# A change to a kernel

A Trainium2 kernel in raw Bass. Each change is traced through the code before it is run; then its result is given, and at the end why.

## The inputs

From the reference program:

~~~python
kernel_name = 'mk_gnn_preln_d1_gnn_r8_69c336'
_drawn_inputs = setup_inputs
def setup_inputs(seed: int=0):
    np.random.seed(seed)
    _w = jnp.asarray
    def _rec_inputs():
        import jax
        import jax.numpy as jnp
        _gk = jax.random.key(seed)
        x = -0.0003713 + 1 * jax.random.normal(jax.random.fold_in(_gk, 1), (12500, 128), jnp.float32)
        _s = jax.random.randint(jax.random.fold_in(_gk, 2), (100000,), 0, 12500, jnp.int32)
        _d = jax.random.randint(jax.random.fold_in(_gk, 3), (100000,), 0, 12500, jnp.int32)
        _loop = jnp.arange(12500, dtype=jnp.int32)
        src = jnp.concatenate([_s, _d, _loop])
        dst = jnp.concatenate([_d, _s, _loop])
        _o = jnp.argsort(dst, stable=True)
        src = src[_o]
        dst = dst[_o]
        return (x, src, dst)
    x, src, dst = _rec_inputs()
    def _L0_gnn_setup():
        import jax, jax.numpy as jnp
        import numpy as np
        N = 12500
        E = 100000
        IN = 128
        OUT = 128
        def layer_norm(x, g, b, eps=1e-05):
            m = x.mean(-1, keepdims=True)
            v = jnp.mean((x - m) ** 2, axis=-1, keepdims=True)
            return (x - m) * jax.lax.rsqrt(v + eps) * g + b
        key = jax.random.key(seed)
        ks = jax.random.split(key, 8)
        s = 1.0 / np.sqrt(IN)
        x = jax.random.normal(ks[0], (N, IN), jnp.float32)
        edge_index = jax.random.randint(ks[1], (2, E), 0, N)
        batch = jnp.zeros((N,), jnp.int32)
        W1a = jax.random.normal(ks[2], (IN, IN), jnp.float32) * s
        W1b = jax.random.normal(ks[3], (IN, IN), jnp.float32) * s
        ln1_g = jnp.ones((IN,), jnp.float32)
        ln1_b = jnp.zeros((IN,), jnp.float32)
        ln2_g = jnp.ones((IN,), jnp.float32)
        ln2_b = jnp.zeros((IN,), jnp.float32)
        w = jnp.ones((IN,), jnp.float32)
        W2a = jax.random.normal(ks[4], (IN, 2 * IN), jnp.float32) * (1.0 / np.sqrt(2 * IN))
        W2b = jax.random.normal(ks[5], (OUT, IN), jnp.float32) * s
        return {'x': x, 'edge_index': edge_index, 'batch': batch, 'W1a': W1a, 'W1b': W1b, 'ln1_g': ln1_g, 'ln1_b': ln1_b, 'w': w, 'ln2_g': ln2_g, 'ln2_b': ln2_b, 'W2a': W2a, 'W2b': W2b}
    _L0_gnn_all = _L0_gnn_setup()
    _L0_gnn_in = {k: v for k, v in _L0_gnn_all.items() if k in ('W1a', 'W1b', 'ln1_g', 'ln1_b', 'w', 'ln2_g', 'ln2_b', 'W2a', 'W2b')}
    del _L0_gnn_all
    return {'x': x, 'src': src, 'dst': dst, 'L0_gnn_W1a': _L0_gnn_in['W1a'], 'L0_gnn_W1b': _L0_gnn_in['W1b'], 'L0_gnn_ln1_g': _L0_gnn_in['ln1_g'], 'L0_gnn_ln1_b': _L0_gnn_in['ln1_b'], 'L0_gnn_w': _L0_gnn_in['w'], 'L0_gnn_ln2_g': _L0_gnn_in['ln2_g'], 'L0_gnn_ln2_b': _L0_gnn_in['ln2_b'], 'L0_gnn_W2a': _L0_gnn_in['W2a'], 'L0_gnn_W2b': _L0_gnn_in['W2b']}
def setup_inputs(seed=0):
    import zlib
    import numpy as np
    out = dict(_drawn_inputs(seed))
    spreads = {'L0_gnn_ln1_g': (1.0, 0.2),
     'L0_gnn_ln1_b': (0.0, 0.1),
     'L0_gnn_w': (1.0, 0.2),
     'L0_gnn_ln2_g': (1.0, 0.2),
     'L0_gnn_ln2_b': (0.0, 0.1)}
    factors = {}
    for name, (base, spread) in spreads.items():
        noise = np.random.default_rng([zlib.crc32(name.encode()), seed]).standard_normal(out[name].shape)
        drawn = base * np.exp(spread * noise) if base else spread * noise
        out[name] = jnp.asarray(drawn.astype(out[name].dtype))
    for name, factor in factors.items():
        out[name] = (out[name] * factor).astype(out[name].dtype)
    return out
~~~

## The kernel

This version passes the check below. Parts that the changes do not touch are left out, as marked.

~~~python
import math
from contextlib import ExitStack
import concourse.bass as bass
from concourse import mybir
F32 = mybir.dt.float32
BF16 = mybir.dt.bfloat16
F16 = mybir.dt.float16
I32 = mybir.dt.int32
ALU = mybir.AluOpType
ACT = mybir.ActivationFunctionType
AX = mybir.AxisListType
ds = bass.ds
P = 128
EPS = 1e-5
BATCH = 7
DN = 14
DWIN = 12
DCOL = 128
STRIDE = 136
CH = 6
NCH = 6
NPRE = 6
RAWS = 71
WIN = 64
PER = DN + CH * NCH
TICKS = CH * NCH
HALF = TICKS // 2
WIDTH = 704
ROW = 386
def gnn_kernel(nc, x, src, dst, W1a, W1b, ln1_g, ln1_b, w, ln2_g, ln2_b, W2a, W2b, out):
    N, D = x.shape
    E, = src.shape
    NT = -(-N // P)
    NPAD = NT * P
    LAST = N - (NT - 1) * P
    ET = -(-E // P)
    EB = -(-ET // P)
    NB = NT // BATCH
    FULL = E // P
    TAIL = E - FULL * P
    PRE = NPRE * CH
    NP = (ET - PRE) // PER
    REST = ET - PRE - NP * PER
    NM = NPRE + NP * NCH
    NS = NM + -(-REST // CH)
# ... lines 46 to 56 stand in the diff
        if s < NM:
            return PRE + (s - NPRE) // NCH * PER + DN + (s - NPRE) % NCH * CH
        return PRE + NP * PER + (s - NM) * CH
# ... lines 60 to 63 left out
    def begins(r):
        return PRE + TICKS * r
    def raw_of(s, k):
        g, last = divmod(s - NPRE, NCH // 2)
# ... lines 68 to 104 left out
    after = {}
    for t in range(done[NP - 1], NT):
        after[t] = T_LAST + 5
# ... lines 108 to 114 left out
    before = [None] * NT
    for t in range(NT):
        turn[t] = lane[:t + 1].count(lane[t])
        before[t] = max((i for i in range(t) if lane[i] == lane[t]), default=None)
# ... lines 119 to 122 left out
    def sums_after(t):
        r = next((r for r in range(NP) if done[r + 1] > t), NP)
        if r < NP:
            return added["dense", r], r % 2, origin[r]
# ... lines 127 to 147 stand in the diff
        end = (b + 1) * BATCH * ROW // 2 - (NT * ROW // 2 - NT * D)
        return min(NB - 3, (end - 1) // (BATCH * D)) + 1 if end > 0 else 0
    def combine_tick(r):
        return begins(r + 1)
    table = nc.dram_tensor("messages", [NPAD, D], F32, kind="Internal").ap()
    with ExitStack() as ctx:
        def sb(name, shape, dt=F32):
            return ctx.enter_context(nc.sbuf_tensor(name, shape, dt))
        def sem(name):
            return ctx.enter_context(nc.semaphore(name))
        def part(whole, at, *shape):
            size = 1
            for n in shape:
                size *= n
            a = whole[:, at:at + size]
            names = "abc"[:len(shape)]
            return a.rearrange(f"p ({' '.join(names)}) -> p {' '.join(names)}", **dict(zip(names, shape)))
        TAB = NT * ROW // 2
        XOFF = TAB - NT * D
        mem = sb("mem", [P, TAB + NRAW * D])
        parts = mem[:, 0:TAB].bitcast(BF16).rearrange("p (t c) -> p t c", c=ROW)
        x_flat = mem[:, XOFF:TAB]
        x_all = part(mem, XOFF, NT, D)
# ... lines 171 to 187 stand in the diff
        xn, hn, hT, z1, aT, z2, fT, hid, res = (lane_buffers(i) for i in range(9))
        src_raw = part(gh, 0, EB, P).bitcast(I32)
        src_f = part(gh, EB * P, EB, P)
        dst_raw = part(nodes, 0, EB, P).bitcast(I32)
        dst_f = part(nodes, EB * P, EB, P)
        w_nat = part(nodes, 2 * EB * P, 5, P)
# ... lines 194 to 206 stand in the diff
        key = sb("key", [P, EB * P])
        key_low = idx[:, :].bitcast(F32)
        idx_dense = idx[:, PRE:PRE + NP * PER].rearrange("p (r k) -> p r k", k=PER)[:, :, 0:DN]
        low_dense = key_low[:, PRE:PRE + NP * PER].rearrange("p (r k) -> p r k", k=PER)[:, :, 0:DN]
        off_i = sb("off_i", [1, ND], I32)
        base_i = sb("base_i", [1, NP + NS], I32)
# ... lines 213 to 219 stand in the diff
        ones = sb("ones", [P, P])
        iota_r = sb("iota_r", [P, NT * DWIN], F16)
        iota_l = sb("iota_l", [P, P], BF16)
# ... lines 223 to 250 left out
        ps = ctx.enter_context(nc.psum_tensor("ps", [P, 8, 512], F32))
        flat = ps[:, :, :].rearrange("p b c -> p (b c)")
        psT = [flat[:, 0:BATCH * P], flat[:, 1024:1024 + BATCH * P]]
        psR = [flat[:, 2048:2048 + BATCH * P], flat[:, 3072:3072 + BATCH * P]]
# ... lines 255 to 261 stand in the diff
        pEh, pEr, pD, pDc = (ps[:, 7, i * P:(i + 1) * P] for i in range(4))
        pDD = ps[:, 7, 2 * P:4 * P].rearrange("p (k n) -> p k n", k=2)
        src_pad, dst_pad, x_pad = sem("src_pad"), sem("dst_pad"), sem("x_pad")
        src_in, dst_in = sem("src_in"), sem("dst_in")
        w_in, vec_in = sem("w_in"), sem("vec_in")
        ident_zero, consts, iota_set, iota_cast = sem("ident_zero"), sem("consts"), sem("iota_set"), sem("iota_cast")
        src_cast, dst_cast = sem("src_cast"), sem("dst_cast")
# ... lines 269 to 275 stand in the diff
        acc_zero = sem("acc_zero")
        x_in = [sem("x_in0"), sem("x_in1")]
        m_stats, m_joined, m_var, m_std, m_rstd, m_norm = (sem(n) for n in ("m_stats", "m_joined", "m_var", "m_std", "m_rstd", "m_norm"))
        m_h, m_hT, m_hTs, m_r, m_relu = (sem(n) for n in ("m_h", "m_hT", "m_hTs", "m_r", "m_relu"))
        r_out = [sem("r_out0"), sem("r_out1")]
        c_high, c_rest, c_mid, c_low = (sem(n) for n in ("c_high", "c_rest", "c_mid", "c_low"))
        r_set, built, taken, applied = sem("r_set"), sem("built"), sem("taken"), sem("applied")
        d_summed, spot_set, d_turned = sem("d_summed"), sem("spot_set"), sem("d_turned")
        got = [[sem(f"got{q}_{k}") for k in range(CH)] for q in range(4)]
        gathers_begun = sem("gathers_begun")
        hot_made, hot_ready, chunk_used = sem("hot_made"), sem("hot_ready"), sem("chunk_used")
        sums_set = sem("sums_set")
        xn_in = [sem(f"xn_in{i}") for i in range(4)]
        first_in, x_src_in = sem("first_in"), sem("x_src_in")
        e_var, e_std, e_rstd, e_norm, e_hs, e_turned, e_copied, e_made, e_msg = (
            sem(n) for n in ("e_var", "e_std", "e_rstd", "e_norm", "e_hs", "e_turned", "e_copied", "e_made", "e_msg"))
        u_h, u_hT, u_hTs = sem("u_h"), sem("u_hT"), sem("u_hTs")
        u_sums = sem("u_sums")
        u_raw, u_small, u_var, u_std, u_scale, u_z1, u_z1T, u_aT, u_y = (
            sem(n) for n in ("u_raw", "u_small", "u_var", "u_std", "u_scale", "u_z1", "u_z1T", "u_aT", "u_y"))
        u_var2, u_std2, u_scale2, u_z2, u_z2T, u_fT, u_hid, u_hids, u_o, u_res = (
            sem(n) for n in ("u_var2", "u_std2", "u_scale2", "u_z2", "u_z2T", "u_fT", "u_hid", "u_hids", "u_o", "u_res"))
        res_out = [sem(f"res_out{i}") for i in range(4)]
        g_idx, g_row, g_got, g_turned, g_copied, g_sum = (
            sem(n) for n in ("g_idx", "g_row", "g_got", "g_turned", "g_copied", "g_sum"))
# ... lines 301 to 303 left out
        block = ctx.enter_context(nc.Block())
        @block.sync
        def _(sp):
# ... lines 307 to 353 left out
            sp.wait_ge(x_in[1], 16 * (NB // 2 - 1))
            sp.wait_ge(x_pad, 1)
            sp.dma_start(x_all[:, NT - BATCH:NT - 1, :], x[(NT - BATCH) * P:(NT - 1) * P, :]
                         .rearrange("(t p) d -> p t d", p=P)).then_inc(x_in[1], 16)
            sp.dma_start(x_all[0:LAST, NT - 1, :], x[(NT - 1) * P:N, :]).then_inc(x_in[1], 16)
# ... lines 359 to 363 left out
            def load_tile(t, q, last=False):
                rows = LAST if last else P
                sp.dma_start(xn[q][0:rows, :], x[ds(t * P, rows), :]).then_inc(xn_in[q], 16)
            def store_tile(t, q, last=False):
                rows = LAST if last else P
                sp.wait_ge(u_res, t + 1)
                sp.dma_start(out[ds(t * P, rows), :], res[q][0:rows, :]).then_inc(res_out[q], 16)
            sp.wait_ge(flag_set, 1)
            flag = sp.value_load(flag_i[0:1, 0:1], min_val=0, max_val=1)
            with sp.If(flag == 0):
                load_tile(0, 0)
                load_tile(1, 1)
# ... lines 376 to 382 stand in the diff
                    store_tile(t, lane[t], last=t == NT - 1)
                    for i in range(t + 1, NT):
                        if before[i] == t:
                            load_tile(i, lane[i], last=i == NT - 1)
                for q in range(4):
                    sp.wait_ge(res_out[q], 16 * lane.count(q))
            with sp.Else():
                sp.dma_start(drow[:, :], dst[0:P].rearrange("(o e) -> o e", o=1)).then_inc(g_row, 16)
                with sp.Fori(1, FULL) as j:
                    sp.wait_ge(g_sum, j)
                    sp.dma_start(drow[:, :], dst[ds(j * P, P)].rearrange("(o e) -> o e", o=1)).then_inc(g_row, 16)
                sp.wait_ge(g_sum, FULL)
                sp.dma_start(drow[:, 0:TAIL], dst[FULL * P:E].rearrange("(o e) -> o e", o=1)).then_inc(g_row, 16)
# ... lines 396 to 407 left out
                for q in range(2):
                    sp.wait_ge(res_out[q], 16 * (NT // 2))
        @block.gpsimd
        def _(pool):
# ... lines 412 to 422 left out
            for g in range(NRAW):
                if g == NR0:
                    pool.wait_ge(idx_set, 1)
                index = idx_first[:, g % 2, g // 2:g // 2 + 1] if g < NR0 else idx[:, raw_tile(g):raw_tile(g) + 1]
# ... lines 427 to 434 stand in the diff
                    in_offset=bass.IndirectOffsetOnAxis(ap=index, axis=0))
            def gather_chunk(s):
                for k in range(chunk_tiles(s)):
                    if raw_of(s, k) is None:
                        at = chunk_first(s) + k
                        gather(s, k, idx[:, at:at + 1]).then_inc(got[s % 4][k], 16)
            for q in range(2):
                pool.wait_ge(r_out[q], 16 * (NB // 2))
# ... lines 443 to 464 left out
        def _(pe):
            pe.wait_ge(consts, 3)
            pe.wait_ge(src_cast, 1)
            def turn_edges(f, turned):
                for b in range(EB):
                    last = nc.tensor.transpose(flat[:, b * P:(b + 1) * P], f[:, b, :], ident[:, :])
# ... lines 471 to 473 left out
            for k in range(len(weights)):
                last = nc.tensor.transpose(flat[:, 2048 + k * P:2048 + (k + 1) * P], w_nat[:, k, :], ident[:, :])
# ... lines 476 to 478 left out
            def turn_h(i, q):
# ... lines 480 to 483 left out
                for k in range(BATCH):
                    last = nc.tensor.transpose(psT[q][:, k * P:(k + 1) * P], hb[:, q, k, :], ident[:, :])
                last.then_inc(m_hT, 1)
            def multiply_h(i, q):
# ... lines 488 to 491 left out
                for k in range(BATCH):
                    last = nc.tensor.matmul(psR[q][:, k * P:(k + 1) * P], hTb[:, q, k * P:(k + 1) * P], W1aT,
                                            start=True, stop=True)
                last.then_inc(m_r, 1)
# ... lines 496 to 502 left out
            pe.wait_ge(m_relu, NB)
# ... lines 504 to 506 left out
            by_period = key[0:1, PRE:PRE + NP * PER].rearrange("p (r k) -> p r k", k=PER)
            nc.tensor.matmul(ps[:, 6, 0:ND], ones[0:1, :], by_period[:, :, 0:DN], start=True, stop=True)
            nc.tensor.matmul(ps[:, 5, 0:NP * NCH], ones[0:1, :], by_period[:, :, DN:PER:CH], start=True, stop=True)
            nc.tensor.matmul(ps[:, 4, 0:NPRE], ones[0:1, :], key[0:1, 0:PRE:CH], start=True, stop=True)
# ... lines 511 to 517 stand in the diff
                pe.wait_ge(u_h, t + 1)
                if earlier is not None:
                    pe.wait_ge(u_res, earlier + 1)
                nc.tensor.transpose(pT[q], hn[q], ident[:, :]).then_inc(u_hT, 1)
# ... lines 522 to 542 left out
            def turn_raw(g):
                pe.wait_ge(e_hs, g + 1)
                if g >= 2:
                    pe.wait_ge(sums_set, added["dense", g // 2 - 1])
# ... lines 547 to 550 left out
            def begin_chunk(s):
                pe.wait_ge(hot_ready, s + 1)
                if s >= 2:
                    pe.wait_ge(sums_set, added["chunk", s - 2])
                nc.tensor.matmul(psC[s % 2], ones[:, :], hot_sum[:, s % 4, :], start=True, stop=True)
            def add_tile(s, k):
# ... lines 557 to 561 left out
                last = nc.tensor.matmul(psS[s % 2], gat[:, s % 4, k * D:(k + 1) * D], hot[:, s % 4, k, :],
                                        start=k == 0, stop=k == n - 1)
                if k == n - 1:
# ... lines 565 to 589 stand in the diff
                pe.wait_ge(spot_set, r + 1)
                pe.wait_ge(e_msg, min(2 * r + 2, NRAW))
                nc.tensor.matmul(pD, d_sum[:, 0:D], spot[:, :], start=True, stop=True)
                nc.tensor.matmul(pDc, d_sum[:, D:2 * D], spot[:, :], start=True, stop=True).then_inc(d_turned, 1)
            flag = pe.value_load(flag_i[0:1, 0:1], min_val=0, max_val=1)
            with pe.If(flag == 0):
                for p in range(TICKS_ALL):
# ... lines 597 to 601 left out
                    for t, o in nodes_at(p):
                        q = lane[t]
                        if o == 0:
                            if q > 1:
                                pe.wait_ge(taken, NBUILD)
                            turn_node_h(t, q, before[t])
                        if o == 1:
                            count, side, first = sums_after(t)
                            pe.wait_ge(sums_set, count)
                            at = t * P - first
# ... lines 612 to 621 left out
                            project(t, q)
                    g, o = divmod(p - PRE, HALF)
                    if 0 <= g < NRAW and o == 6:
# ... lines 625 to 632 stand in the diff
                    for r in range(NP):
                        if p == combine_tick(r) + 2:
                            place(r)
            with pe.Else():
                def turn_tile(j, first):
# ... lines 638 to 640 left out
                    nc.tensor.transpose(ps[:, 0, 0:P], gat[:, 0, 0:P], ident[:, :]).then_inc(g_turned, 1)
# ... lines 642 to 656 left out
        def _(act):
# ... lines 658 to 662 left out
            def normalise(i, q):
# ... lines 664 to 667 left out
                for k in range(BATCH):
                    t = b * BATCH + k
                    last = nc.scalar.activation(hb[:, q, k, :], x_flat[:, ds(t * D, D)], ACT.Relu,
                                                scale=rs_all[:, ds(t, 1)], bias=nm_all[:, ds(t, 1)])
# ... lines 672 to 706 left out
            def high_part(b):
                if covered(b):
                    act.wait_ge(c_low, covered(b))
                nc.scalar.copy(part_of(b, 0), messages(b)).then_inc(c_high, 1)
            def mid_part(b):
                act.wait_ge(c_rest, b + 1)
                nc.scalar.copy(part_of(b, 1), messages(b)).then_inc(c_mid, 1)
            def columns_of(batch):
                return nc.values_load_multi_w_load_instructions(
                    off_i[0:1, batch * DN:(batch + 1) * DN], engines=[mybir.EngineType.Activation],
                    min_val=0, max_val=STRIDE - DWIN, skip_runtime_bounds_check_because="the flag says that they are in range")[1]
# ... lines 718 to 731 stand in the diff
            def node_h(t, q, n):
                act.wait_ge(xn_in[q], 16 * n)
                nc.scalar.activation(hn[q], xn[q], ACT.Relu, scale=rs_all[:, ds(t, 1)],
                                     bias=nm_all[:, ds(t, 1)]).then_inc(u_h, 1)
            def keep_node_h(t, q, n):
                act.wait_ge(u_hT, t + 1)
                nc.scalar.copy(hT[q], pT[q]).then_inc(u_hTs, 1)
# ... lines 739 to 758 left out
            def raw_h(g):
                act.wait_ge(e_norm, g + 1)
                nc.scalar.activation(e_h[:, :], x_src[:, g, :], ACT.Relu,
                                     scale=e_sc[:, 1:2], bias=e_sc[:, 2:3]).then_inc(e_hs, 1)
            def raw_keep(g):
                act.wait_ge(e_turned, g + 1)
                nc.scalar.copy(e_hT[:, :], pEh).then_inc(e_copied, 1)
            def raw_relu(g):
                s = NPRE + g * (NCH // 2) + NCH // 2 - 1
                act.wait_ge(e_made, g + 1)
# ... lines 769 to 774 stand in the diff
            with act.If(flag == 0):
                for q in range(2):
                    act.wait_ge(r_out[q], 16 * (NB // 2))
                high_part(0)
                for p in range(TICKS_ALL):
# ... lines 780 to 786 stand in the diff
                        if o == 0:
                            keep_node_h(*at)
                        if o == 2:
                            std_sum(*at)
# ... lines 791 to 807 left out
                    if p in convert_at:
                        b = convert_at[p]
                        behind = b + 1 < NB and covered(b + 1) <= b
# ... lines 811 to 821 stand in the diff
                        act.wait_ge(c_low, NB)
            with act.Else():
                act.wait_ge(g_sum, ET)
# ... lines 825 to 829 left out
                        one_node(2 * i + q, q, i + 1)
        @block.vector
        def _(dve):
# ... lines 833 to 838 stand in the diff
            nc.vector.tensor_copy(src_f[:, :, :], src_raw[:, :, :]).then_inc(src_cast, 1)
            dve.wait_ge(src_turned, 1)
            nc.vector.tensor_copy(idx[:, :], flat[:, 0:EB * P]).then_inc(idx_set, 1)
# ... lines 842 to 847 left out
            nc.vector.tensor_copy(iota_r[:, :], iota_f[:, :]).then_inc(iota_cast, 1)
            def base_at(s):
                return ND + (s - NPRE if NPRE <= s < NM else NP * NCH + (s if s < NPRE else NPRE + s - NM))
            def find_keys():
                dve.wait_ge(dst_turned, 1)
                nc.vector.tensor_copy(key[:, :], flat[:, 0:EB * P]).then_inc(dst_set, 1)
                dve.wait_ge(idx_set, 1)
                nc.vector.tensor_scalar(parted, idx_dense, 7, None, ALU.arith_shift_right).then_inc(prep, 1)
# ... lines 856 to 858 left out
                nc.vector.tensor_copy(base_b[:, ND + NP * NCH:ND + NS], ps[:, 4, 0:NPRE + NS - NM]).then_inc(prep, 1)
                dve.wait_ge(prep, 2)
                by_period = key[:, PRE:PRE + NP * PER].rearrange("p (r k) -> p r k", k=PER)
                dense_b = base_b[:, 0:ND].rearrange("p (r j) -> p r j", j=DN)
                chunk_b = base_b[:, ND:ND + NP * NCH].rearrange("p (r c) -> p r c", c=NCH)
                nc.vector.tensor_tensor(off_b, dense_b, dense_b[:, :, 0:1].broadcast_to([P, NP, DN]),
                                        ALU.subtract).then_inc(prep, 1)
                dve.wait_ge(dst_set, 1)
                nc.vector.tensor_tensor(by_period[:, :, 0:DN], by_period[:, :, 0:DN], dense_b, ALU.subtract)
                for c in range(NCH):
                    a = DN + c * CH
                    nc.vector.tensor_tensor(by_period[:, :, a:a + CH], by_period[:, :, a:a + CH],
                                            chunk_b[:, :, c:c + 1].broadcast_to([P, NP, CH]), ALU.subtract)
# ... lines 872 to 879 stand in the diff
                                      base_b[0:1, ND + NP * NCH:ND + NP * NCH + NPRE])
                nc.vector.tensor_scalar(rel[:, ND + NP * NCH + NPRE:ND + NS], base_b[0:1, ND + NP * NCH + NPRE:ND + NS],
                                        shift_o[:, NP:NP + 1], None, ALU.subtract)
                nc.vector.memset(bad[:, :], 0.0).then_inc(prep, 1)
# ... lines 884 to 922 stand in the diff
            def find_places():
                nc.vector.tensor_scalar(past, off_b, iota_p[:, 0:1], None, ALU.is_le).then_inc(pos_made, 1)
                dve.wait_ge(pos_made, 1)
                nc.vector.tensor_scalar(off_b[:, :, 0], off_b[:, :, DN - 1], float(DWIN), iota_p[:, 0:1],
                                        ALU.add, ALU.is_le).then_inc(pos_made, 1)
                nc.vector.tensor_reduce(pos[:, :], past, AX.X, ALU.add).then_inc(pos_made, 1)
                dve.wait_ge(pos_made, 3)
                nc.vector.scalar_tensor_tensor(out=pos[:, :], in0=off_b[:, :, 0], scalar=float(2 * P), in1=pos[:, :],
                                               op0=ALU.mult, op1=ALU.subtract).then_inc(pos_made, 1)
                dve.wait_ge(pos_made, 4)
                nc.vector.tensor_scalar(pos[:, :], pos[:, :], iota_p[:, 0:1], 1.0, ALU.add, ALU.add).then_inc(pos_made, 1)
# ... lines 934 to 937 left out
            def set_diagonals():
                dve.wait_ge(vec_in, 16 * len(vectors))
                dve.wait_ge(consts, 3)
                nc.vector.tensor_scalar(vec2[:, 0:1], vec[:, 2:3], 1.0, None, ALU.add).then_inc(vec_set, 1)
# ... lines 942 to 945 left out
            def spreads(i, q, extra=0):
                b = 2 * i + q
                dve.wait_ge(x_in[q], 16 * (i + 1) + extra)
                for k in range(BATCH):
                    last = nc.vector.bn_stats(st1[:, q, k, :], x_flat[:, ds((b * BATCH + k) * D, D)])
# ... lines 951 to 1004 left out
            def rest_of(b):
                dve.wait_ge(c_high, b + 1)
                nc.vector.tensor_tensor(messages(b), messages(b), part_of(b, 0), ALU.subtract).then_inc(c_rest, 1)
            def low_part(b):
                dve.wait_ge(c_mid, b + 1)
                nc.vector.tensor_tensor(part_of(b, 2), messages(b), part_of(b, 1), ALU.subtract)
                nc.vector.memset(parts[:, b * BATCH:(b + 1) * BATCH, 3 * D:3 * D + 1], 1.0).then_inc(c_low, 1)
# ... lines 1012 to 1024 stand in the diff
                if s >= 4:
                    dve.wait_ge(chunk_used, s - 3)
                nc.vector.tensor_tensor(hot[:, s % 4, 0:n, :], win.unsqueeze(1).broadcast_to([P, n, WIN]),
                                        key[:, a:a + n].unsqueeze(2).broadcast_to([P, n, WIN]),
                                        ALU.is_equal).then_inc(hot_made, 1)
            def ready_counts(s):
                dve.wait_ge(hot_made, s + 1)
                nc.vector.tensor_reduce(hot_sum[:, s % 4, :], hot[:, s % 4, 0:chunk_tiles(s), :].rearrange("p k w -> p w k"),
                                        AX.X, ALU.add).then_inc(hot_ready, 1)
            def add_chunk(s):
                side, count, at = chunk_period(s) % 2, added["chunk", s], NP + base_at(s) - ND
                at = dve.value_load(base_i[0:1, at:at + 1], min_val=0, max_val=WIDTH - WIN)
                dve.wait_ge(chunk_used, s + 1)
                dve.wait_ge(sums_set, count - 1)
# ... lines 1039 to 1045 stand in the diff
                if r == 0:
                    dve.wait_ge(pos_made, 5)
                nc.vector.tensor_scalar(spot[:, :], iota_n[:, :], pos[:, r:r + 1], None,
                                        ALU.is_equal).then_inc(spot_set, 1)
            def add_dense(r):
                side, count = r % 2, added["dense", r]
                at = dve.value_load(base_i[0:1, r:r + 1], min_val=0, max_val=WIDTH - P)
                dve.wait_ge(d_turned, r + 1)
                dve.wait_ge(sums_set, count - 1)
                nc.vector.tensor_tensor(both[:, side, :, ds(at, P)], both[:, side, :, ds(at, P)], pDD,
                                        ALU.add).then_inc(sums_set, 1)
            def shift(r):
# ... lines 1058 to 1060 left out
                dve.wait_ge(sums_set, count)
                nc.vector.tensor_copy(both[:, 1 - side, :, 0:WIDTH - gone], both[:, side, :, gone:WIDTH]).then_inc(sums_set, 1)
                nc.vector.memset(both[:, 1 - side, :, WIDTH - gone:WIDTH], 0.0).then_inc(sums_set, 1)
# ... lines 1064 to 1086 left out
            def agg_norm(t, q, n):
# ... lines 1088 to 1090 left out
                nc.vector.tensor_scalar(z1[q], pSum[q], mv2[:, q, 0:1], small[:, q, 4:5],
                                        ALU.subtract, ALU.mult).then_inc(u_z1, 1)
# ... lines 1093 to 1097 left out
            def mix_norm(t, q, n):
# ... lines 1099 to 1102 left out
                nc.vector.tensor_scalar(z2[q], pY[q], mv3[:, q, 0:1], small[:, q, 6:7],
                                        ALU.subtract, ALU.mult).then_inc(u_z2, 1)
            def residual(t, q, n):
# ... lines 1106 to 1109 left out
                nc.vector.tensor_tensor(res[q], pOut[q], xn[q], ALU.add).then_inc(u_res, 1)
            dve.wait_ge(flag_set, 1)
            flag = dve.value_load(flag_i[0:1, 0:1], min_val=0, max_val=1)
            for q in range(2):
                dve.wait_ge(r_out[q], 16 * (NB // 2))
            dve.wait_ge(w_turned, 1)
            with dve.If(flag == 0):
# ... lines 1117 to 1125 stand in the diff
                        if p % CH == 0 and 0 < p // CH < NS:
                            add_chunk(p // CH - 1)
                        if p == END:
# ... lines 1129 to 1137 left out
                        for t, o in nodes_at(p):
                            at = t, lane[t], turn[t]
# ... lines 1140 to 1154 left out
                        if p % CH == 1 and p // CH + 2 < NS:
                            ready_hot(p // CH + 2)
                        if p % CH == 2 and p // CH + 2 < NS:
# ... lines 1158 to 1166 stand in the diff
                        if b and covered(b) < b:
                            low_part(b - 1)
                        if b + 1 == NB or covered(b + 1) > b:
                            low_part(b)
            with dve.Else():
# ... lines 1172 to 1175 left out
                def add_edges(j, n):
                    dve.wait_ge(g_row, 16 * (j + 1))
                    dve.wait_ge(g_turned, j + 1)
                    nc.vector.tensor_copy(gT[:, :], ps[:, 0, 0:P]).then_inc(g_copied, 1)
                    dve.drain()
                    with dve.Fori(0, n) as e:
                        at = dve.value_load(drow[0:1, ds(e, 1)], min_val=0, max_val=N - 1)
# ... lines 1183 to 1186 left out
                with dve.Fori(0, FULL) as j:
                    nc.vector.tensor_copy(idx_now[:, 0:1], idx[:, ds(j, 1)]).then_inc(g_idx, 1)
# ... lines 1189 to 1216 left out
~~~

## The check

Each version is built for the chip and then run in the instruction-level simulator with its race detector on. The run must end, and the outputs must be finite and agree with the reference within bounds. A version can fail by a data race, a semaphore race, a deadlock, NaN or inf, wrong values, a read of memory that it has not written, or a refusal by the build. The simulator fills memory that was never written with NaN and refuses most reads of bytes that still belong to an earlier tile.

## Change 1, to the kernel above

~~~diff
--- before.py
+++ after.py
@@ -46,11 +46,11 @@
     ND = NP * DN
     NRAW = min(RAWS, 2 * NP)
     NR0 = 10
-    HI = (NT + NT // 2 % 2 + 1) // 2 // 2 * 2
-    HIS = ((0, HI), (HI, NT))
+    HI = -(-NT // 3)
+    HIS = ((0, HI), (HI, 2 * HI), (2 * HI, NT))
     END = PRE + NP * TICKS + REST
     assert D == P and NT % BATCH == 0 and NB % 2 == 0 and 0 < REST and TAIL and EB * P >= ET
-    assert all((b - a) % 2 == 0 and (b - a) // 2 * DWIN <= 512 for a, b in HIS)
+    assert HI * DWIN <= 512
     def chunk_first(s):
         if s < NPRE:
             return s * CH
@@ -127,21 +127,18 @@
         s = next((s for s in range(NM, NS) if settled(chunk_first(s) + chunk_tiles(s)) > t), NS - 1)
         return added["chunk", s], NP % 2, origin[NP]
     def build_of(b):
-        return b // (2 * DN), b // DN % 2, b % DN
-    NBUILD = 2 * DN * NP
-    build_tick = {b: (PRE - 1) * b // DN for b in range(DN)}
-    for b in range(DN, NBUILD):
-        half, j = b // DN - 1, b % DN
-        build_tick[b] = PRE + HALF * half + 1 + int(1.2 * j)
-    build_at = {p: b for b, p in build_tick.items()}
+        return b // (3 * DN), b // DN % 3, b % DN
+    NBUILD = 3 * DN * NP
+    build_at = {}
+    for b in range(NBUILD):
+        r, h, j = build_of(b)
+        p = begins(r - 1) + 14 + TICKS // 3 * h + TICKS // 3 * j // DN
+        build_at[p] = build_at.get(p, []) + [b]
     def applies_at(p):
         r, o = (p - PRE) // TICKS, (p - PRE) % TICKS
-        if 0 <= r < NP and 2 <= o < HALF:
-            i, n = o - 2, HALF - 2
-            return r, range(HI * i // n, HI * (i + 1) // n)
-        if 0 <= r < NP and o >= HALF:
-            i, n = o - HALF, HALF
-            return r, range(HI + (NT - HI) * i // n, HI + (NT - HI) * (i + 1) // n)
+        if 0 <= r < NP and o >= 2:
+            i, n = o - 2, TICKS - 2
+            return r, range(NT * i // n, NT * (i + 1) // n)
         return r, range(0)
     convert_at = {(PRE - 1) * b // NB: b for b in range(NB)}
     def covered(b):
@@ -171,17 +168,18 @@
         x_src = part(mem, TAB, NRAW, D)
         acc_full = mem[:, 0:NPAD]
         cnt_full = mem[0:1, NPAD:2 * NPAD]
-        blocks = sb("blocks", [P, HI * STRIDE])
-        A = blocks[:, :].bitcast(BF16).rearrange("p (h i c) -> p h i c", h=2, c=STRIDE)
+        blocks = sb("blocks", [P, NT * STRIDE // 2])
+        A = blocks[:, :].bitcast(BF16).rearrange("p (i c) -> p i c", c=STRIDE)
         gh = sb("gh", [P, 4 * CH * (D + WIN)])
         gat = part(gh, 0, 4, CH * D)
         hot = part(gh, 4 * CH * D, 4, CH, WIN)
         nodes = sb("nodes", [P, 4 * WIDTH + 18 * D])
         both = nodes[:, 0:4 * WIDTH].rearrange("p (s k n) -> p s k n", s=2, k=2)
         acc, cnt = both[:, :, 0, :], both[0:1, :, 1, :]
-        ones_hot = sb("ones_hot", [P, HI * DWIN + DN * P // 2])
-        R = ones_hot[:, 0:HI * DWIN].bitcast(BF16).rearrange("p (q c) -> p q c", q=2)
-        low = ones_hot[:, HI * DWIN:HI * DWIN + DN * P // 2].bitcast(BF16).rearrange("p (j c) -> p j c", j=DN)
+        RW = 3 * HI * DWIN // 2
+        ones_hot = sb("ones_hot", [P, RW + DN * P // 2])
+        R = ones_hot[:, 0:RW].bitcast(BF16).rearrange("p (q c) -> p q c", q=3)
+        low = ones_hot[:, RW:RW + DN * P // 2].bitcast(BF16).rearrange("p (j c) -> p j c", j=DN)
         def lane_buffers(i):
             return [part(nodes, 4 * WIDTH + (2 * i + q) * D, D) for q in range(2)] + \
                 [part(blocks, (2 * i + q) * D, D) for q in range(2)]
@@ -194,13 +192,13 @@
         base_b = nodes[:, 2 * EB * P + 5 * P:2 * EB * P + 5 * P + ND + NS]
         hb = part(blocks, 0, 2, BATCH, D)
         hTb = part(blocks, 2 * BATCH * D, 2, BATCH * P)
-        RB = HI * STRIDE - 2 * BATCH * D
+        RB = NT * STRIDE // 2 - 2 * BATCH * D
         rb = part(blocks, RB, 2, BATCH * D)
         iota_f = blocks[:, RB:RB + NT * DWIN]
         parted = part(blocks, 4 * BATCH * D, NP, DN).bitcast(I32)
         off_b = part(blocks, 4 * BATCH * D + ND, NP, DN)
-        past = part(blocks, 4 * BATCH * D + 2 * ND, NP, DN)
-        assert 4 * BATCH * D + 3 * ND <= RB
+        past = part(ones_hot, ND + NS + 1, NP, DN)
+        assert 4 * BATCH * D + 2 * ND <= RB and 2 * ND + NS + 1 <= RW + DN * P // 2
         rel = ones_hot[0:1, 0:ND + NS]
         hot_sum = sb("hot_sum", [P, 4, WIN])
         idx = sb("idx", [P, EB * P], I32)
@@ -213,7 +211,7 @@
         shift_o = sb("shift_o", [1, NP + 1])
         idx_first = sb("idx_first", [P, 2, NR0 // 2], I32)
         idx_now = sb("idx_now", [P, 1], I32)
-        bad = sb("bad", [P, 16])
+        bad, limit, hit = (sb(n, [P, 16]) for n in ("bad", "limit", "hit"))
         flag_i = sb("flag_i", [1, 1], I32)
         pos = sb("pos", [P, NP])
         ident = sb("ident", [P, P])
@@ -255,7 +253,7 @@
         psS = [ps[:, q, 0:WIN] for q in range(2)]
         psC = [ps[:, q, WIN:2 * WIN] for q in range(2)]
         psSC = [ps[:, q, 0:2 * WIN].rearrange("p (k n) -> p k n", k=2) for q in range(2)]
-        psA = ps[:, 2:4, :]
+        psA = [ps[:, 2 + q, :] for q in range(2)]
         psD = ps[0:DCOL, 4, 0:3 * D + 1]
         pSum, pY, pOut, pT = ([ps[:, bank, a:a + P] for bank in (5, 6, 2, 3)] for a in (0, 128, 256, 384))
         pCnt = [ps[:, bank, 256:257] for bank in (5, 6, 2, 3)]
@@ -269,7 +267,7 @@
         src_turned, dst_turned = sem("src_turned"), sem("dst_turned")
         idx_set, dst_set = sem("idx_set"), sem("dst_set")
         base_sent, prep, pos_made, low_made = sem("base_sent"), sem("prep"), sem("pos_made"), sem("low_made")
-        a_zero = sem("a_zero")
+        a_zero, rest_zero = sem("a_zero"), sem("rest_zero")
         bad_set, bad_summed, flag_set = sem("bad_set"), sem("bad_summed"), sem("flag_set")
         w_turned, w_set = sem("w_turned"), sem("w_set")
         vec_set, diag_set = sem("vec_set"), sem("diag_set")
@@ -376,7 +374,7 @@
                 late = next(t for t in range(NT) if lane[t] > 1)
                 for t in range(NT):
                     if start[t] + 20 > start[late] and (t == 0 or start[t - 1] + 20 <= start[late]):
-                        sp.wait_ge(applied, 2 * NP)
+                        sp.wait_ge(applied, 3 * NP)
                         for i in range(late, NT):
                             if before[i] is None:
                                 load_tile(i, lane[i], last=i == NT - 1)
@@ -427,8 +425,6 @@
                 nc.gpsimd.indirect_dma_start(
                     out=x_src[:, g, :], out_offset=None, in_=x,
                     in_offset=bass.IndirectOffsetOnAxis(ap=index, axis=0)).then_inc(x_src_in, 16)
-            pool.wait_ge(m_r, NB)
-            nc.gpsimd.memset(blocks[:, 0:HI * STRIDE // 2], 0.0).then_inc(a_zero, 1)
             def gather(s, k, index):
                 return nc.gpsimd.indirect_dma_start(
                     out=gat[:, s % 4, k * D:(k + 1) * D], out_offset=None, in_=table,
@@ -511,7 +507,7 @@
             nc.tensor.matmul(ps[:, 4, NPRE:NPRE + NS - NM], ones[0:1, :], key[0:1, PRE + NP * PER:ET:CH],
                              start=True, stop=True).then_inc(base_sent, 1)
             pe.wait_ge(bad_set, 1)
-            nc.tensor.matmul(ps[0:1, 7, 0:1], ones[:, 0:1], bad[:, 8:9], start=True, stop=True).then_inc(bad_summed, 1)
+            nc.tensor.matmul(ps[0:1, 7, 0:1], ones[:, 0:1], hit[:, 13:14], start=True, stop=True).then_inc(bad_summed, 1)
             pe.wait_ge(diag_set, 2)
             pe.wait_ge(flag_set, 1)
             def turn_node_h(t, q, earlier=None):
@@ -565,25 +561,23 @@
                     last.then_inc(chunk_used, 1)
             def build(b):
                 batch, h, j = build_of(b)
-                n = (HIS[h][1] - HIS[h][0]) // 2 * DWIN
+                n = (HIS[h][1] - HIS[h][0]) * DWIN
                 pe.wait_ge(r_set, b + 1)
-                if b:
-                    pe.wait_ge(taken, b)
-                for i in range(2):
-                    last = nc.tensor.matmul(psA[:, i, 0:n], low[:, j, :], R[:, b % 2, i * n:(i + 1) * n],
-                                            start=True, stop=True)
-                last.then_inc(built, 1)
+                if b >= 2:
+                    pe.wait_ge(taken, b - 1)
+                nc.tensor.matmul(psA[b % 2][:, 0:n], low[:, j, :], R[:, b % 3, 0:n],
+                                 start=True, stop=True).then_inc(built, 1)
             def apply(r, hi):
-                h = hi >= HI
-                if hi in (0, HI):
-                    pe.wait_ge(taken, 2 * DN * r + DN * (h + 1))
+                h = hi // HI
+                if hi % HI == 0:
+                    pe.wait_ge(taken, 3 * DN * r + DN * (h + 1))
                 if hi == 0 and r:
                     pe.wait_ge(d_summed, r)
                 if r == 0 and hi % BATCH == 0:
                     pe.wait_ge(c_low, hi // BATCH + 1)
-                last = nc.tensor.matmul(psD, A[:, int(h), hi - HIS[h][0], 0:DCOL], parts[:, hi, 0:3 * D + 1],
+                last = nc.tensor.matmul(psD, A[:, hi, 0:DCOL], parts[:, hi, 0:3 * D + 1],
                                         start=hi == 0, stop=hi == NT - 1)
-                if hi in (HI - 1, NT - 1):
+                if hi + 1 == HIS[h][1]:
                     last.then_inc(applied, 1)
             def place(r):
                 pe.wait_ge(d_summed, r + 1)
@@ -625,8 +619,8 @@
                         turn_raw(g)
                     if 0 <= g < NRAW and o == 8:
                         multiply_raw(g)
-                    if p in build_at:
-                        build(build_at[p])
+                    for b in build_at.get(p, ()):
+                        build(b)
                     r, his = applies_at(p)
                     for hi in his:
                         apply(r, hi)
@@ -718,14 +712,16 @@
             def take_block(b, at):
                 batch, h, j = build_of(b)
                 hi0, hi1 = HIS[h]
-                n = (hi1 - hi0) // 2
+                n = (hi1 - hi0) * DWIN
                 act.wait_ge(built, b + 1)
                 if batch:
-                    act.wait_ge(applied, 2 * batch - 1 + h)
+                    act.wait_ge(applied, 3 * batch - 2 + h)
                 elif j == 0:
-                    act.wait_ge(a_zero, h + 1)
-                nc.scalar.copy(A[:, h, 0:2 * n, ds(at, DWIN)].rearrange("p (b i) c -> p b i c", b=2),
-                               psA[:, :, 0:n * DWIN].rearrange("p b (i c) -> p b i c", c=DWIN)).then_inc(taken, 1)
+                    act.wait_ge(a_zero, 1)
+                    if h:
+                        act.wait_ge(rest_zero, h)
+                nc.scalar.copy(A[:, hi0:hi1, ds(at, DWIN)],
+                               psA[b % 2][:, 0:n].rearrange("p (i c) -> p i c", c=DWIN)).then_inc(taken, 1)
             def take_sums(t, q, n):
                 nc.scalar.copy(acc[:, q, 0:P], acc_full[:, ds(t * P, P)]).then_inc(u_sums, 1)
                 nc.scalar.copy(cnt[:, q, 0:P], cnt_full[:, ds(t * P, P)]).then_inc(u_sums, 1)
@@ -769,6 +765,12 @@
                 if s >= 4:
                     act.wait_ge(chunk_used, s - 3)
                 nc.scalar.activation(gat[:, s % 4, (CH - 1) * D:CH * D], pEr, ACT.Relu).then_inc(e_msg, 1)
+            act.wait_ge(m_r, NB)
+            nc.scalar.activation(blocks[:, 0:4 * BATCH * D], ones[:, 0:1].broadcast_to([P, 4 * BATCH * D]),
+                                 ACT.Identity, scale=0.0).then_inc(a_zero, 1)
+            act.wait_ge(dst_turned, 1)
+            nc.scalar.activation(both.rearrange("p s k n -> p (s k n)"), ones[:, 0:1].broadcast_to([P, 4 * WIDTH]),
+                                 ACT.Identity, scale=0.0).then_inc(sums_set, 1)
             act.wait_ge(vec_in, 16 * len(vectors))
             act.wait_ge(flag_set, 1)
             flag = act.value_load(flag_i[0:1, 0:1], min_val=0, max_val=1)
@@ -780,7 +782,7 @@
                     for t, o in nodes_at(p + 2):
                         if o == 0:
                             if lane[t] > 1:
-                                act.wait_ge(applied, 2 * NP)
+                                act.wait_ge(applied, 3 * NP)
                             node_h(t, lane[t], turn[t])
                     for t, o in nodes_at(p):
                         at = t, lane[t], turn[t]
@@ -811,11 +813,11 @@
                         if behind:
                             high_part(b + 1)
                         mid_part(b)
-                    if p in build_at:
-                        batch, h, j = build_of(build_at[p])
+                    for block in build_at.get(p, ()):
+                        batch, h, j = build_of(block)
                         if h == 0 and j == 0:
                             columns = columns_of(batch)
-                        take_block(build_at[p], columns[j])
+                        take_block(block, columns[j])
                     if p in convert_at and b + 1 < NB and not behind:
                         high_part(b + 1)
                     if p == PRE - 1:
@@ -833,6 +835,9 @@
             nc.vector.memset(ones[:, :], 1.0).then_inc(consts, 1)
             nc.vector.memset(eps[:, :], EPS).then_inc(consts, 1)
             nc.vector.memset(dst_raw[:, EB - 1, :], N).then_inc(dst_pad, 1)
+            limits = (WIN, WIN, WIN, DWIN, WIDTH - WIN + 1, STRIDE - DWIN + 1, DWIN + 1, DCOL, WIDTH - P + 1, 0, 0, 0, 1)
+            for i, n in enumerate(limits):
+                nc.vector.memset(limit[:, i:i + 1], float(n))
             for r in range(NP + 1):
                 nc.vector.memset(shift_o[:, r:r + 1], float(origin[r]))
             dve.wait_ge(src_in, 48)
@@ -872,8 +877,7 @@
                 for s in (*range(NPRE), *range(NM, NS)):
                     tiles, at = key[:, chunk_first(s):chunk_first(s) + chunk_tiles(s)], base_at(s)
                     nc.vector.tensor_scalar(tiles, tiles, base_b[:, at:at + 1], None, ALU.subtract)
-                nc.vector.tensor_tensor(rel[:, 0:ND].rearrange("p (r j) -> p r j", j=DN), dense_b[0:1, :, :],
-                                        shift_o[:, 0:NP].unsqueeze(2).broadcast_to([1, NP, DN]), ALU.subtract)
+                nc.vector.tensor_tensor(rel[:, 0:NP], dense_b[0:1, :, 0], shift_o[:, 0:NP], ALU.subtract)
                 nc.vector.tensor_tensor(rel[:, ND:ND + NP * NCH].rearrange("p (r c) -> p r c", c=NCH), chunk_b[0:1, :, :],
                                         shift_o[:, 0:NP].unsqueeze(2).broadcast_to([1, NP, NCH]), ALU.subtract)
                 nc.vector.tensor_copy(rel[:, ND + NP * NCH:ND + NP * NCH + NPRE],
@@ -884,39 +888,34 @@
                 dve.wait_ge(prep, 4)
                 nc.vector.tensor_tensor(off_b, off_b, iota_n[:, 0:DN].unsqueeze(1).broadcast_to([P, NP, DN]),
                                         ALU.add).then_inc(prep, 1)
-                nc.vector.tensor_copy(base_i[:, 0:NP], rel[:, 0:ND].rearrange("p (r j) -> p r j", j=DN)[:, :, 0])
+                nc.vector.tensor_copy(base_i[:, 0:NP], rel[:, 0:NP])
                 nc.vector.tensor_copy(base_i[:, NP:NP + NS], rel[:, ND:ND + NS])
                 first_tiles, last_tiles = key[:, 0:PRE], key[:, PRE + NP * PER:ET]
                 nc.vector.tensor_reduce(bad[:, 0:1], by_period[:, :, DN:PER], AX.XY, ALU.max)
                 nc.vector.tensor_reduce(bad[:, 1:2], last_tiles, AX.X, ALU.max)
-                nc.vector.tensor_reduce(bad[:, 10:11], first_tiles, AX.X, ALU.max)
-                nc.vector.tensor_reduce(bad[:, 2:3], by_period[:, :, 0:DN], AX.XY, ALU.max)
-                nc.vector.tensor_reduce(bad[0:1, 3:4], rel[:, ND:ND + NS], AX.X, ALU.max)
-                nc.vector.tensor_reduce(bad[0:1, 5:6], rel[:, 0:ND], AX.X, ALU.max)
-                nc.vector.tensor_reduce(bad[:, 6:7], key[:, 0:ET], AX.X, ALU.min)
-                nc.vector.tensor_reduce(bad[0:1, 7:8], rel[:, 0:ND + NS], AX.X, ALU.min)
+                nc.vector.tensor_reduce(bad[:, 2:3], first_tiles, AX.X, ALU.max)
+                nc.vector.tensor_reduce(bad[:, 3:4], by_period[:, :, 0:DN], AX.XY, ALU.max)
+                nc.vector.tensor_reduce(bad[0:1, 4:5], rel[:, ND:ND + NS], AX.X, ALU.max)
+                nc.vector.tensor_reduce(bad[0:1, 8:9], rel[:, 0:NP], AX.X, ALU.max)
+                nc.vector.tensor_reduce(bad[:, 9:10], key[:, 0:ET], AX.X, ALU.min)
+                nc.vector.tensor_reduce(bad[0:1, 10:11], rel[:, ND:ND + NS], AX.X, ALU.min)
+                nc.vector.tensor_reduce(bad[0:1, 11:12], rel[:, 0:NP], AX.X, ALU.min)
                 dve.wait_ge(prep, 5)
                 nc.vector.tensor_copy(off_i[:, :].rearrange("p (r j) -> p r j", j=DN), off_b[0:1, :, :])
-                nc.vector.tensor_reduce(bad[0:1, 4:5], off_b[0:1, :, DN - 1], AX.X, ALU.max)
+                nc.vector.tensor_reduce(bad[0:1, 5:6], off_b[0:1, :, DN - 1], AX.X, ALU.max)
                 nc.vector.tensor_tensor(past[:, :, 1:DN], off_b[:, :, 1:DN], off_b[:, :, 0:DN - 1], ALU.subtract)
                 nc.vector.tensor_tensor(past[:, :, 0], off_b[:, :, DN - 1], by_period[:, :, DN - 1], ALU.add).then_inc(prep, 1)
                 dve.wait_ge(prep, 6)
                 nc.vector.scalar_tensor_tensor(out=by_period[:, :, 0:DN], in0=parted, scalar=float(DWIN),
                                                in1=by_period[:, :, 0:DN], op0=ALU.mult, op1=ALU.add)
-                nc.vector.tensor_reduce(bad[:, 9:10], past[:, :, 1:DN], AX.XY, ALU.min)
-                nc.vector.tensor_reduce(bad[:, 11:12], past[:, :, 1:DN], AX.XY, ALU.max)
-                nc.vector.tensor_reduce(bad[:, 12:13], past[:, :, 0], AX.X, ALU.max).then_inc(prep, 1)
+                nc.vector.tensor_reduce(bad[:, 12:13], past[:, :, 1:DN], AX.XY, ALU.min)
+                nc.vector.tensor_reduce(bad[:, 6:7], past[:, :, 1:DN], AX.XY, ALU.max)
+                nc.vector.tensor_reduce(bad[:, 7:8], past[:, :, 0], AX.X, ALU.max).then_inc(prep, 1)
                 dve.wait_ge(prep, 7)
-                checks = ((0, WIN, ALU.is_ge), (1, WIN, ALU.is_ge), (10, WIN, ALU.is_ge), (2, DWIN, ALU.is_ge),
-                          (3, WIDTH - WIN + 1, ALU.is_ge), (4, STRIDE - DWIN + 1, ALU.is_ge), (11, DWIN + 1, ALU.is_ge),
-                          (12, DCOL, ALU.is_ge), (5, WIDTH - P + 1, ALU.is_ge), (6, 0, ALU.is_lt), (7, 0, ALU.is_lt),
-                          (9, 1, ALU.is_lt))
-                for n, (m, limit, beyond) in enumerate(checks):
-                    if n:
-                        dve.wait_ge(prep, 7 + n)
-                    nc.vector.scalar_tensor_tensor(out=bad[:, 8:9], in0=bad[:, m:m + 1], scalar=float(limit),
-                                                   in1=bad[:, 8:9], op0=beyond, op1=ALU.add).then_inc(prep, 1)
-                dve.wait_ge(prep, 7 + len(checks))
+                nc.vector.tensor_tensor(hit[:, 0:9], bad[:, 0:9], limit[:, 0:9], ALU.is_ge)
+                nc.vector.tensor_tensor(hit[:, 9:13], bad[:, 9:13], limit[:, 9:13], ALU.is_lt).then_inc(prep, 1)
+                dve.wait_ge(prep, 8)
+                nc.vector.tensor_reduce(hit[:, 13:14], hit[:, 0:13], AX.X, ALU.add)
                 dve.drain().then_inc(bad_set, 1)
                 dve.wait_ge(bad_summed, 1)
                 nc.vector.tensor_scalar(flag_i[:, :], ps[0:1, 7, 0:1], 1.0, None, ALU.min).then_inc(flag_set, 1)
@@ -1012,13 +1011,13 @@
             def ready_block(b):
                 batch, h, j = build_of(b)
                 (hi0, hi1), at = HIS[h], PRE + batch * PER + j
-                if b >= 2:
-                    dve.wait_ge(built, b - 1)
+                if b >= 3:
+                    dve.wait_ge(built, b - 2)
                 if b == 0:
                     dve.wait_ge(low_made, 2)
                 if h == 0:
                     nc.vector.tensor_scalar(low[:, j, :], iota_l[:, :], key_low[:, at:at + 1], None, ALU.is_equal)
-                nc.vector.tensor_scalar(R[:, b % 2, 0:(hi1 - hi0) * DWIN], iota_r[:, hi0 * DWIN:hi1 * DWIN],
+                nc.vector.tensor_scalar(R[:, b % 3, 0:(hi1 - hi0) * DWIN], iota_r[:, hi0 * DWIN:hi1 * DWIN],
                                         key[:, at:at + 1], None, ALU.is_equal).then_inc(r_set, 1)
             def ready_hot(s):
                 n, a = chunk_tiles(s), chunk_first(s)
@@ -1039,7 +1038,7 @@
                 nc.vector.tensor_tensor(both[:, side, :, ds(at, WIN)], both[:, side, :, ds(at, WIN)], psSC[s % 2],
                                         ALU.add).then_inc(sums_set, 1)
             def sum_dense(r):
-                dve.wait_ge(applied, 2 * r + 2)
+                dve.wait_ge(applied, 3 * r + 3)
                 nc.vector.tensor_reduce(d_sum[:, 0:D], psD[:, 0:3 * D].rearrange("p (k d) -> p d k", k=3), AX.X, ALU.add)
                 nc.vector.tensor_copy(d_sum[:, D:2 * D], psD[:, 3 * D:3 * D + 1].broadcast_to([DCOL, D])).then_inc(d_summed, 1)
             def ready_spot(r):
@@ -1117,9 +1116,10 @@
                 for s in range(2):
                     ready_hot(s)
                     ready_counts(s)
-                nc.vector.memset(both, 0.0).then_inc(sums_set, 1)
                 part_sources()
                 find_places()
+                dve.wait_ge(pos_made, 5)
+                nc.vector.memset(blocks[:, 4 * BATCH * D:RB], 0.0).then_inc(rest_zero, 1)
                 dve.wait_ge(x_src_in, 16 * NRAW)
                 for p in range(-1, TICKS_ALL):
                     if p >= 0:
@@ -1158,9 +1158,9 @@
                             ready_counts(p // CH + 2)
                     if p == PRE - 1:
                         dve.wait_ge(c_low, NB)
-                        nc.vector.memset(blocks[:, HI * STRIDE // 2:HI * STRIDE], 0.0).then_inc(a_zero, 1)
-                    if p + 1 in build_at:
-                        ready_block(build_at[p + 1])
+                        nc.vector.memset(blocks[:, RB:NT * STRIDE // 2], 0.0).then_inc(rest_zero, 1)
+                    for b in build_at.get(p + 1, ()):
+                        ready_block(b)
                     if p in convert_at:
                         b = convert_at[p]
                         rest_of(b)
~~~

### Trace

1. The hunks in order.
 - HI becomes ceil(98/3)=33; HIS has three groups: 0–33, 33–66, 66–98.
 - `build_of`, `NBUILD`, `build_at` (now lists) and `applies_at` are rescheduled.
 - `blocks` becomes 98·68=6664 words, and A has one index i. R gets three slots, RW=594. RB=4872. `past` moves into `ones_hot`.
 - New `limit` and `hit`; `psA` is a list of banks 2 and 3; new semaphore `rest_zero`.
 - SP and ACT wait for `applied` at 3·NP.
 - The Pool memset of `blocks` and its `m_r` wait go. PE sums `hit[:, 13:14]`; `build` and `apply` are rewritten.
 - ACT: `take_block` rewritten, zeroes of `blocks` and `both` added, loop variable `block`.
 - DVE: limits, shorter `rel`, renumbered `bad`, two compares, `ready_block`, `sum_dense`, `rest_zero` memsets, no memset of `both`.

2. Constants. ET=1661, PRE=36, PER=50, so NP=32, REST=25, NM=198, NS=203, ND=448, NB=14, NBUILD=1344. A group is 33·12=396 columns (384 for the last), within one 512-word bank.

3. Schedule. For r=0, `begins(-1)`=0: h=0 runs at ticks 14–25, h=1 at 26–37, h=2 at 38–49. The offset 12j//14 doubles up at j=0,1 and j=7,8. For period r+1 the groups fall at offsets 14–25 and 26–37 of period r, then 2–13 of its own. The order of b is therefore the order of ticks, as the counters need.

4. Applying. Offset o covers 98(o-2)//34 onward. hi=32 and 33 come at o=13, hi=65 at o=24, hi=66 at o=25, hi=97 at o=35. `taken` for h=1 (complete at o=1) is needed at o=13, and for h=2 (complete at o=13) at o=25. Retaking waits `3 * batch - 2 + h`: for batch=1, h=0 that is 1, posted at o=13 while the take is at o=14; h=1 needs 2, posted at o=24, take at o=26; h=2 needs 3, posted at o=35, take at o=2 of the next period. No wait points forward in the tick order. `sum_dense` waits 3r+3, and r=31 gives 96=3·NP, the value SP and ACT wait for.

5. Can a slot be overwritten early? R[b%3]: DVE waits `built` at b-2, so build b-3 has finished reading. `low[:, j, :]` is rewritten at h=0, while its last reader was b-14 (h=2, same j), covered by the same wait. psA: PE build b waits `taken` at b-1, so b-2 has left that bank. ACT reading bank 2 while PE writes bank 3 is no collision, since the Trainium skill puts the PSUM hazard on a shared bank and quadrant. Builds 0 and 1 have no `taken` wait; banks 2–3 last held transposes copied out to `key` (`dst_set`) by DVE, and `r_set` comes later from that engine. Lanes above 1 use banks 2–3 only after `taken, NBUILD`.

6. Is A wholly zeroed first? Group 0 is words 0–2244, group 1 2244–4488, group 2 4488–6664. ACT zeroes 0–3584, DVE 3584–4872 and then 4872–6664. Group 1 waits `rest_zero` 1 and group 2 waits 2, so every word has an ordered writer. The second memset is at p=35, after `c_low` NB, whose last increment follows the conversion at p=32; group 2 starts at 38.

7. May ACT clear 0–3584? Those bytes are `hb` (1792 words) and `hTb` (1792). `m_r` at NB means that every matmul reading `hTb` is complete, and the transposes preceded it. `parted` and `off_b` occupy 3584–4480, outside. DVE clears them after `pos_made` 5, the fifth and final increment of `find_places`. `rb` begins at 4872 and is untouched until `r_out` has been waited for. `ones` reaches ACT through PE's `consts` wait and `m_r`. Scale 0.0 times 1.0 plus zero gives zero.

8. `both` is `nodes` 0–2816, over `dst_raw` (0–1664) and part of `dst_f` (1664–3328). ACT waits `dst_turned`, posted by PE after transposing `dst_f`; the cast that read `dst_raw` preceded that. `w_nat` at 3328 and `base_b` at 3968–4619 lie outside. The one `sums_set` increment replaces the one removed from DVE, and `add_chunk` waits `count - 1`, so the first DVE update is held behind ACT's write. The fallback path also sees ACT zero it before its own `take_sums` on ACT. Could ACT's wait on `dst_turned` block PE? PE's preceding printed wait is `m_relu` NB, and the relu loop is ahead of the added lines; the line posting `dst_turned` is left out.

9. `past` is at 652–1100 of 1490 words; `rel` ends at 651. It overlaps `low` from 594. First `low` write is at p=13 in `ready_block(0)`, after the `pos_made` 5 wait, so the last read of `past` is finished. `rel` is read only into `base_i` and `bad`, also earlier. `rel[:, NP:ND]` is no longer written; the reads are now `rel[:, 0:NP]` and `rel[:, ND:...]`, so nothing unwritten is read.

10. Flag. `bad` is zeroed whole before `prep` 4. Columns 0–8 use is_ge with limits 64, 64, 64, 12, 641, 125, 13, 128, 577; columns 9–12 use is_lt with 0, 0, 0, 1. Columns 4, 5, 8, 10, 11 are written on partition 0 only, and zero elsewhere trips none of them. Column 12 (minimum step, limit 1) is written on all partitions. `prep` 8 is the increment of the second compare; `hit` 0–12 are then all written, and the drain precedes `bad_set`. The Trainium skill warns that consecutive DVE operations are not a safe read after write; the `prep` 8 wait separates compare and reduce. `limit` was written much earlier, with several self-waits between.

11. Removed Pool wait `m_r` NB: the gathers of `table` still wait on both `r_out`, which follow the relu. Raw gathers write `x_src`, preceding the removed lines. Nothing else printed depended on it.

12. Names. On ACT `block` is local, so `b` keeps its conversion value for the later `high_part(b+1)`; the outer `block` decorator is unaffected. On DVE `b` is reassigned by `convert_at[p]` after the build loop. SBUF shrinks by 142 words and grows by 32.

13. Nothing found fails. The riskiest access is ACT zeroing `both` over the destination arrays, closed by `act.wait_ge(dst_turned, 1)`; next is the split zeroing of A, closed by `act.wait_ge(rest_zero, h)`. The remaining doubt lies in omitted lines, such as the other users of these buffers. The forecast is a pass.

Verdict before the run: it passes the check (chance of passing: 80 in 100).

### Result

The version failed with a data race.

~~~text
RaceCondition: Single-core race (core 0)
WRITE(blocks) without proper synchronization with prior op WRITE(blocks) which is Activation instruction #142, but this WRITE is only synchronized with Activation instructions through #139.
Prior Instruction I-17955 : ACT TensorCopy out=[dt.bfloat16@blocks_set:R[Activation_tmp_17958][[13328, 128], [136, 33], [1, 12]]] in=[dt.float32@ps_set+1024:[[4096, 128], [1, 396]]]  update:S[taken]++1
Current Instruction I-17961 : ACT TensorCopy out=[dt.bfloat16@blocks_set:R[Activation_tmp_17964][[13328, 128], [136, 33], [1, 12]]] in=[dt.float32@ps_set+1536:[[4096, 128], [1, 396]]]  update:S[taken]++1
~~~

## Trying a fix

The message names two ACT copies into `blocks`: the prior one, #142, reads bank 2 (`ps_set+1024`), the current one bank 3 (`+1536`). They are consecutive calls of `take_block`, of an even and an odd `b`. Each writes 33 rows of 12 columns at a register offset. The flag allows steps of 1 to 12 between a period's offsets, so a step below `DWIN` makes neighbouring windows overlap, and the later must win.

Before, `build(b)` waited for `taken` at `b`, and through `built` ordered the takes. The change's `pe.wait_ge(taken, b - 1)` orders take `b` only behind take `b - 2`. Step 5 checked the banks, not the destination. The repair must order take `b` behind take `b - 1`; a wait on ACT does so and keeps the two-bank overlap.

~~~diff
--- before.py
+++ after.py
@@ -715,4 +715,6 @@
                 n = (hi1 - hi0) * DWIN
                 act.wait_ge(built, b + 1)
+                if b:
+                    act.wait_ge(taken, b)
                 if batch:
                     act.wait_ge(applied, 3 * batch - 2 + h)
~~~

With `taken` at `b`, copies 0 to `b - 1` have completed before copy `b` starts, so overlapping windows land in order. The count comes from earlier ACT copies only, and their builds need nothing later, so the wait adds no cycle. PE can still fill the other bank meanwhile. No space is added. The remaining risk is a second fault behind this one, in the new zeroing or the final lanes, where some users stand in left-out lines. Chance of passing: 88 in 100.

The patched version passed the check.

The run confirms that ordering successive copies on ACT removes the report and leaves a passing version; it was not run on a chip. The patch cures the fault and keeps both banks, so PE can still build ahead. It also waits at each group's first copy after the start, where the preceding copy fills other rows: slightly more order than needed. The other hunks were tested only together, so none is proven alone.

## Why change 1 failed

The rule that decides the case, that issue order on ACT does not order two overlapping writes, comes from the checker's message. Before the change, `if b: pe.wait_ge(taken, b)` in `build` protected the copies, although it also guarded the two banks of `psA`.

Harm on a chip is unclear: the Trainium skill calls ScalarE's queue strict FIFO, and no run on a chip is shown.

The trace in hindsight. Step 5 fell short: it tested `pe.wait_ge(taken, b - 1)` only as protection of the `psA` bank ("so b-2 has left that bank") and asked nothing of the destination of the copies. Step 6 covered who zeroes A, and step 4 the reuse of a group across batches; neither visited two successive windows of one group. Step 11 listed only the removed Pool wait, though `build` had also lost a stronger one. Step 13's "Nothing found fails" followed from that omission. It was also wrong that the riskiest access was ACT zeroing `both` and that the remaining doubt lay in omitted lines, since the fault is in printed ones. Step 8's remark on the fallback path names only the same issue order on ACT, and that path has lines left out.

The printed code showed it: `ds(at, DWIN)` with `at` taken from `off_i`, the limits 1 and `DWIN + 1` on the steps, and no wait on `taken` in the new `take_block`. Step 3 had even recorded that j=0 and 1 fall on one tick, which puts their copies on ACT in the same tick.

To carry over. When a change weakens or removes a wait, as this double buffer does from b to b-1, list every ordering the old wait gave, including the one between successive writes by the consumer into overlapping windows of its destination; here the same engine's issue order did not satisfy the checker.
